# A change to a kernel

A Trainium2 kernel in raw Bass. Each change is traced through the code before it is run; then its result is given, and at the end why.

## The inputs

From the reference program:

~~~python
kernel_name = 'mk_macaron_d2_jaxref_r8_605f00'
~~~

The reference program's inputs, by name, type and shape:

~~~text
L0_attn_X: float32 [16, 512, 128]
L0_attn_W_Q: float32 [8, 128, 16]
L0_attn_W_K: float32 [8, 128, 16]
L0_attn_W_V: float32 [8, 128, 16]
L0_attn_W_G: float32 [128, 128]
L0_attn_W_O: float32 [128, 128]
L0_attn_gn_weight: float32 [128]
L0_attn_gn_bias: float32 [128]
L0_ffn_kernel: float32 [128, 128]
L0_ffn_bias: float32 [128]
L0_ffn_a: float32 [128, 16]
L0_ffn_b: float32 [16, 128]
L1_attn_Wq: float32 [128, 128]
L1_attn_Wk: float32 [128, 128]
L1_attn_Wv: float32 [256, 128]
L1_attn_Wg: float32 [256, 128]
L1_attn_Wo: float32 [128, 256]
L1_attn_gnorm_w: float32 [64]
L1_ffn_w_router: float32 [128]
L1_ffn_W1: float32 [128, 512]
L1_ffn_b1: float32 [512]
L1_ffn_W2: float32 [512, 128]
L1_ffn_b2: float32 [128]
~~~

## The kernel

This version passes the check below. Parts that the changes do not touch are left out, as marked.

~~~python
from contextlib import ExitStack
import numpy as np
import concourse.bass as bass
from concourse import mybir
ALU = mybir.AluOpType
ACT = mybir.ActivationFunctionType
AX = mybir.AxisListType
F32 = mybir.dt.float32
BF16 = mybir.dt.bfloat16
I32 = mybir.dt.int32
P = 128
NB, NT = 16, 4
S = NT * P
EPS = 1e-5
H0, E0 = 8, 16
H1, K1, V1 = 4, 32, 64
VF = H1 * V1
G = 4
FH = 512
NF = FH // P
TOPK = S // 2
# ... lines 22 to 24 left out
UNROLL = 4
LN_STEPS = ("stats", "mv", "sq", "ve", "rstd", "t", "xt")
YB, CB, X1, X2 = 4, 5, 6, 7
class Slot:
    def __init__(self, k, residue, count, landed):
        self.k, self.residue, self.count, self.landed = k, residue, count, landed
    def batch(self, d):
        return self.k + d
    def buf(self, d, n=2):
# ... lines 34 to 45 stand in the diff
        held = {}
        def at(scale, offset):
            if (scale, offset) not in held:
                held[scale, offset] = eng.snap(i * scale + offset)
            return held[scale, offset]
        def looped(k):
            run(k, Slot(i * UNROLL + k, k % UNROLL, lambda d: at(UNROLL, start + k + d + 1),
                        lambda d: at(8 * UNROLL, 16 * ((k + d) // 2 + 1))))
        for k in range(first, first + UNROLL):
            looped(k)
    for k in range(first + loops * UNROLL, last + 1):
        peeled(k)
def program(nc, x, xt_d, wq0, wk0, wv0, wg0, wo0, gnw, gnb, kern, bias, fa, fb,
            wq1, wk1, wv1, wg1, wo1, gcol, wr, w1, b1, w2, b2,
            ident_d, cen_d, tri_d, bd0_d, bd1_d, hm_d, rot0_d, rot1_d, blk_d, rs_d, out):
    with ExitStack() as ctx:
# ... lines 62 to 67 left out
        bd0 = sb("bd0", [P, P])
        bd1 = sb("bd1", [P, VF])
        hm = sb("hm", [P, 2])
        rot = sb("rot", [P, 2, 2 * S])
# ... lines 72 to 74 left out
        w_qkvg = sb("w_qkvg", [P, 4, P])
# ... lines 76 to 80 left out
        vmean = sb("vmean", [P, H0])
        w_ffn = sb("w_ffn", [P, P])
# ... lines 83 to 93 left out
        base = sb("base", [P, NB * S])
# ... lines 95 to 98 left out
        xtin = [sb(f"xtin{p}", [P, S]) for p in range(2)]
        xb = sb("xb", [P, NT, P])
        x1 = [sb(f"x1_{p}", [P, NT, P]) for p in range(4)]
        gate = [sb(f"gate{p}", [P, NT * VF]) for p in range(2)]
        x2 = sb("x2", [P, NT, P])
        x2b = sb("x2b", [P, NT, P])
# ... lines 105 to 108 left out
        ve = {n: sb(f"ve_{n}", [P, NT]) for n in ("ln_f1", "ln_f2", "ln_mod")}
        rstd = {n: sb(f"rstd_{n}", [P, NT]) for n in ("ln_f1", "ln_f2", "ln_mod")}
# ... lines 111 to 113 left out
        xt = {n: sb(f"xt_{n}", [P, NT, P]) for n in ("p", "c", "r")}
# ... lines 115 to 117 left out
        va = [sb(f"va{p}", [P, NT, H0, 32]) for p in range(2)]
# ... lines 119 to 125 left out
        grstd = sb("grstd", [P, 4 * H0])
        sq = sb("sq", [P, NT * VF])
        t2 = sb("t2", [P, NT * VF])
# ... lines 129 to 131 left out
        th = t2[:]
        PS = ctx.enter_context(nc.psum_tensor("ps", [P, 8 * BANK], F32))
        def bank(k, a=0, n=BANK):
            return PS[:, k * BANK + a:k * BANK + a + n]
        def by_head(v, c):
            w = v[:, c]
            return bass.AP(w.tensor, w.offset, [w.ap[0], [64, G], [48, 2], [1, E0]])
# ... lines 139 to 156 left out
        def wait(eng, name, count):
            if not isinstance(count, int) or count > 0:
                eng.wait_ge(s[name], count)
        block = ctx.enter_context(nc.Block())
        @block.sync
        def _(sp):
            def load_x(b, p):
                sp.dma_start(xin[p][:], x[bass.ds(b, 1)].rearrange("a (j p) n -> (a p) j n", p=P)) \
                    .then_inc(s[f"x_in{p}"], 16)
                sp.dma_start(xtin[p][:], xt_d[bass.ds(b, 1)].rearrange("a p n -> (a p) n")) \
                    .then_inc(s[f"xt_in{p}"], 16)
# ... lines 168 to 202 left out
            sp.wait_ge(s["prod"], NB)
            sp.dma_start(rot[:].rearrange("p a n -> p (a n)"), rot1_d).then_inc(s["rot_in"], 16)
            def store_x(b):
                sp.dma_start(out[bass.ds(b, 1)].rearrange("a (j p) n -> (a p) j n", p=P),
                             base[:, bass.ds(b * S, S)].rearrange("p (j n) -> p j n", j=NT)).then_inc(s["store"], 16)
# ... lines 208 to 213 left out
            sp.wait_ge(s["store"], 16 * NB)
# ... lines 215 to 217 left out
        def _(pe):
            def transpose4(st, src, k):
                for j in range(NT):
                    mm = nc.tensor.transpose(bank(k, j * P, P), src[:, j, :], ident[:])
                mm.then_inc(s[f"{st}_t"], 1)
            def tilewise(out_at, src, w, signal=None):
                for j in range(NT):
                    mm = nc.tensor.matmul(out_at(j), src[:, j, :], w, start=True, stop=True, skip_group_check=True)
                if signal:
                    mm.then_inc(s[signal], 1)
            def tiles(k, width=P):
                return lambda j: bank(k, j * width, width)
            def transpose_qk(k, count):
                wait(pe, "qkr", count)
                for q in range(2):
                    for j in range(NT):
                        mm = nc.tensor.transpose(bank(k + q, j * P, P), qkr[:, q, j, :], ident[:])
                mm.then_inc(s["tqk"], 1)
            def scores_a(pair):
                for c in pair:
                    for g in range(G):
                        rows = slice(32 * g, 32 * g + 32)
                        at = bank(g, (c % 2) * 2 * P, 2 * P).rearrange("p (e n) -> p e n", e=2)
                        mm = nc.tensor.matmul(at, qkt[rows, 1, c * P:(c + 1) * P], qm[rows, :, c * P:(c + 1) * P],
                                              start=(c == pair[0]), stop=True, skip_group_check=True)
                mm.then_inc(s["sc01" if pair[0] == 0 else "sc23"], 1)
            def scores_b():
                for c in range(NT):
                    for g in range(G):
                        rows = slice(32 * g, 32 * g + 32)
                        mm = nc.tensor.matmul(bank(g, c * P, P), qkt[rows, 1, c * P:(c + 1) * P],
                                              qkt[rows, 0, c * P:(c + 1) * P], start=(c == 0), stop=True,
                                              skip_group_check=True)
                mm.then_inc(s["sc01"], 1)
            def states_a(k, sl):
                for c in range(NT - 1):
                    at = bank(k, c * P, P).rearrange("p (g e n) -> p g e n", g=G, e=2)
                    mm = nc.tensor.matmul(at, qkr[:, 1, c, :], by_head(va[sl.buf(1)], c), start=True, stop=True,
                                          skip_group_check=True)
                mm.then_inc(s["state"], 1)
            def states_b(k, sl):
                for c in range(NT - 1):
                    mm = nc.tensor.matmul(bank(k, c * VF, VF), qkr[:, 1, c, :], vv[sl.buf(1)][:, c, :], start=True,
                                          stop=True, skip_group_check=True)
                mm.then_inc(s["state"], 1)
# ... lines 263 to 279 left out
            def attend_b(c, sl):
# ... lines 281 to 283 left out
                at = YB * BANK + c * VF
                if c:
                    nc.tensor.matmul(PS[:, at:at + VF], qkt[:, 0, c * P:(c + 1) * P], um[:, c - 1, :], start=True,
                                     stop=False, skip_group_check=True)
                for hd in range(H1):
                    mm = nc.tensor.matmul(PS[:, at + hd * V1:at + (hd + 1) * V1], sc[:, c, hd * P:(hd + 1) * P],
                                          vv[sl.buf(0)][:, c, hd * V1:(hd + 1) * V1], start=(c == 0 and hd == 0),
                                          stop=True, skip_group_check=True)
                mm.then_inc(s["y"] if c == NT - 1 else s[f"av{c}"], 1)
            def routed_up(f, k):
                nc.tensor.matmul(bank(k), w1_s[:, f, :], xt["r"][:].rearrange("p j n -> p (j n)"),
                                 start=True, stop=True).then_inc(s[f"h{f}"], 1)
            def routed_down(f, k, count):
                wait(pe, f"act{f}", count)
                if f == 0:
                    nc.tensor.matmul(bank(k), ones_b[:], bias_2[:].rearrange("p j n -> p (j n)"),
                                     start=True, stop=False, skip_group_check=True)
                for j in range(NT):
                    mm = nc.tensor.matmul(bank(k, j * P, P), hid[:, f, j * P:(j + 1) * P],
                                          w2_s[:, f, :], start=False, stop=(f == NF - 1 and j == NT - 1),
                                          skip_group_check=True)
                if f == NF - 1:
                    mm.then_inc(s["mod"], 1)
# ... lines 307 to 311 left out
            nc.tensor.matmul(bank(5, 0, VF), cen, w_g1[:], start=True, stop=True)
            pe.wait_ge(s["w_step"], W_VALUE)
            nc.tensor.matmul(bank(2), cen, w_qkvg[:].rearrange("p a n -> p (a n)"), start=True, stop=True)
            pe.wait_ge(s["w_step"], W_KERNEL)
            nc.tensor.matmul(bank(3, 0, P), cen, w_ffn[:], start=True, stop=True).then_inc(s["w_pe"], 1)
            pe.wait_ge(s["w_late"], 16 * N_LATE)
            pe.wait_ge(s["w_step"], W_STEPS)
            pe.wait_ge(s["w_pool"], W_POOL)
            def score_rows(n0):
                pe.wait_ge(s["k_dve"], n0 + 2)
# ... lines 322 to 356 stand in the diff
                    transpose4("ln_ret", x1[sl.buf(1, 4)], CB)
                if score:
# ... lines 359 to 366 stand in the diff
                    wait(pe, "gy", old)
                    for j in range(NT):
                        mm = nc.tensor.transpose(bank(CB, j * P, P), t2[:, j * P:(j + 1) * P], ident[:])
# ... lines 370 to 415 stand in the diff
                        for j in range(NT):
                            mm = nc.tensor.transpose(bank(X1 + k, j * P, P),
                                                     t2[:, j * VF + k * P:j * VF + (k + 1) * P], ident[:])
                    mm.then_inc(s["tg"], 1)
                if score:
                    attend_b(0, sl)
                if complete:
                    wait(pe, "gt", old)
                    for j in range(NT):
                        for k in range(2):
                            mm = nc.tensor.matmul(bank(X1, j * P, P), gt[:, k, j * P:(j + 1) * P], w_o1[:, k, :],
                                                  start=(k == 0), stop=(k == 1), skip_group_check=True)
                    mm.then_inc(s["wo"], 1)
                if prepare:
                    if score:
                        wait(pe, "msk3", now)
                    wait(pe, "x1", new)
                    transpose4("ln_ret", x1[sl.buf(1, 4)], 0)
                if score:
                    attend_b(1, sl)
                    attend_b(2, sl)
                if prepare:
                    wait(pe, "ln_ret_xt", new)
                    tilewise(tiles(2), xt["p"], w_qkv1[:, 0:P])
# ... lines 440 to 464 stand in the diff
                    wait(pe, "act1", old)
                    routed_up(3, 0)
                    if prepare:
                        wait(pe, "qm", new)
                    if not score:
# ... lines 470 to 475 stand in the diff
                    nc.tensor.matmul(bank(4, 0, 1), blkb[:], rankb.bitcast(BF16)[:, 0:1],
                                     start=True, stop=True).then_inc(s["k_pe"], 1)
                pe.wait_ge(s["k_dve"], n0 + K_STEPS - 1)
# ... lines 479 to 488 stand in the diff
            def copy_xt(st, dst, k, count):
                wait(act, f"{st}_t", count)
                nc.scalar.copy(dst[:].rearrange("p j n -> p (j n)"), bank(k)).then_inc(s[f"{st}_xt"], 1)
            def hidden(f, k, count):
                wait(act, f"h{f}", count)
                nc.scalar.activation(hid[:, f, :], bank(k), ACT.Gelu_apprx_tanh,
                                     bias=b1_s[:, f:f + 1]).then_inc(s[f"act{f}"], 1)
            def store_y(k, b, count):
                wait(act, "mod", count)
                nc.scalar.copy(yall[:, bass.ds(b * S, S)], bank(k)).then_inc(s["ystore"], 1)
            def normalise(count):
                wait(act, "nmr", count)
                for j in range(NT):
                    last = nc.scalar.activation(h[:, j, :], x2[:, j, :], ACT.Identity, bias=nmr[:, j:j + 1],
                                                scale=rstd["ln_mod"][:, j:j + 1])
                last.then_inc(s["ln_mod_xn"], 1)
            def masked_q(k, e):
                return nc.scalar.activation(qm[:, e, :], bank(k), ACT.Copy, scale=hm[:, e:e + 1])
# ... lines 507 to 517 left out
            act.wait_ge(s["w_pool"], 1)
            nc.scalar.activation(gve[:, 0:1], mhalf[:, 0:1], ACT.Gelu_apprx_tanh)
            act.wait_ge(s["w_pe"], 1)
# ... lines 521 to 534 stand in the diff
                    wait(act, "tg", old)
                    nc.scalar.copy(gt[:, 0, :], bank(CB)).then_inc(s["gt"], 1)
# ... lines 537 to 573 stand in the diff
                    wait(act, "tg", old)
                    nc.scalar.copy(gt[:].rearrange("p k n -> p (k n)"), PS[:, X1 * BANK:(X2 + 1) * BANK]) \
                        .then_inc(s["gt"], 1)
                if prepare:
# ... lines 578 to 583 stand in the diff
                    for j in range(NT):
                        last = nc.scalar.activation(vv[sl.buf(1)][:, j, :], bank(j // 2, (j % 2) * VF, VF), ACT.Copy,
                                                    scale=r_new[:, 1, j:j + 1])
                    last.then_inc(s["v"], 1)
                if score:
                    wait(act, "y", now)
                    nc.scalar.activation(sq[:], PS[:, YB * BANK:(YB + 2) * BANK], ACT.Square).then_inc(s["sq"], 1)
                if prepare:
                    wait(act, "g_mm", new)
                    for j in range(NT):
                        last = nc.scalar.activation(th[:, j * VF:(j + 1) * VF], bank(X1, j * VF, VF), ACT.Tanh,
# ... lines 595 to 615 stand in the diff
                for j in range(NT):
                    y = yall[:, bass.ds(i * 2 * S + S + j * P, P)]
                    last = nc.scalar.activation(y, y, ACT.Copy, scale=wcol[:, bass.ds(i * 2 * NT + NT + j, 1)])
                last.then_inc(s["weighted"], 1)
        @block.gpsimd
        def _(pool):
            def root(st, count):
                wait(pool, f"{st}_ve", count)
                nc.gpsimd.tensor_tensor(rstd[st][:], ve[st][:], mhalf[:, 0:NT], ALU.pow).then_inc(s[f"{st}_rstd"], 1)
            def root_ret(sl):
                wait(pool, "ln_ret_ve", sl.count(1))
                v = ve_ret[sl.buf(1, 4)][:].rearrange("p (a j) -> p a j", a=1).to_broadcast((P, 2, NT))
                nc.gpsimd.tensor_tensor(r_ret[sl.buf(1, 4)][:], v, powers[:], ALU.pow).then_inc(s["ln_ret_rstd"], 1)
            def group_root(n, count):
                wait(pool, "gve", count)
                nc.gpsimd.tensor_tensor(grstd[:, 0:n], gve[:, 0:n], mhalf[:, 0:n], ALU.pow) \
                    .then_inc(s["grstd"], 1)
# ... lines 633 to 640 left out
            def router_product(count):
                wait(pool, "ln_mod_xn", count)
                nc.gpsimd.tensor_tensor(rp[:], h[:], tiles_of(wr_b), ALU.mult).then_inc(s["rprod"], 1)
            def input_bias(sl, d):
                wait(pool, f"x_in{sl.buf(d)}", sl.landed(d))
                nc.gpsimd.tensor_tensor(xb[:], xin[sl.buf(d)][:], tiles_of(bias_b), ALU.add).then_inc(s["xb"], 1)
# ... lines 647 to 650 left out
            nc.gpsimd.memset(powers[:, 1, :], -1.0).then_inc(s["w_pool"], 1)
            pool.wait_ge(s["w_step"], 1)
            nc.gpsimd.partition_all_reduce(amax[:, 1:2], amax[:, 0:1], P, bass.bass_isa.ReduceOp.max) \
# ... lines 654 to 663 stand in the diff
                    wait(pool, "yn", old)
                    y4 = t2[:, 0:S].rearrange("p (j n) -> p j n", j=NT)
# ... lines 666 to 671 stand in the diff
                if prepare:
                    root_ret(sl)
                if complete:
# ... lines 675 to 686 stand in the diff
                if complete:
                    root("ln_mod", old)
                    router_product(old)
                if score:
                    group_root(4 * H1, now)
                if prepare:
                    sum_states(VF, new)
            pool.wait_ge(s["w_pool"], W_POOL)
# ... lines 695 to 702 stand in the diff
                nc.gpsimd.tensor_tensor(base[:, at], base[:, at], yall[:, at], ALU.add).then_inc(s["out_pool"], 1)
        @block.vector
        def _(dve):
            def variance(st, src, dst, count):
                for j in range(NT):
                    last = nc.vector.bn_stats(st6[st][:, j, :], src[:, j, :])
                last.then_inc(s[f"{st}_stats"], 1)
# ... lines 710 to 713 left out
                if st == "ln_mod":
# ... lines 715 to 722 left out
            def negative_mean(count):
                wait(dve, "ln_mod_rstd", count)
                nc.vector.scalar_tensor_tensor(nmr[:], mv["ln_mod"][:, 0, :], -0.5, rstd["ln_mod"][:], ALU.mult,
                                               ALU.mult).then_inc(s["nmr"], 1)
            def flat(ap):
                return ap.rearrange("p j n -> p (j n)")
            def scaled_sum(k, r, src, dst, done, signal, count):
                wait(dve, done, count)
                for j in range(NT):
                    last = nc.vector.scalar_tensor_tensor(dst[:, j, :], bank(k, j * P, P), r[:, j:j + 1], src[:, j, :],
                                                          ALU.mult, ALU.add)
                last.then_inc(s[signal], 1)
                wait(dve, signal, count)
            def products(k, count):
                wait(dve, "qk", count)
                qk = PS[:, k * BANK:(k + 2) * BANK]
                swapped = qk.rearrange("p (m e) -> p m e", e=2)[:, :, ::-1]
                nc.vector.tensor_tensor(ra[:], qk, rot[:, 0], ALU.mult)
                nc.vector.tensor_tensor(rb[:].rearrange("p (m e) -> p m e", e=2), swapped,
                                        rot[:, 1].rearrange("p (m e) -> p m e", e=2), ALU.mult) \
                    .then_inc(s["prod"], 1)
# ... lines 744 to 747 left out
            def causal_a(c, sl):
                wait(dve, "sc01" if c < 2 else "sc23", sl.count(0))
                src = PS[:, 0:G * BANK].rearrange("p (b n) -> p b n", b=G)[:, :, (c % 2) * 2 * P:(c % 2 + 1) * 2 * P]
                nc.vector.tensor_tensor(sc[:, c].rearrange("p (b e n) -> p b e n", b=G, e=2),
                                        src.rearrange("p b (e n) -> p b e n", e=2),
                                        tri[:].rearrange("p (b e n) -> p b e n", b=1, e=1).to_broadcast((P, G, 2, P)),
                                        ALU.mult).then_inc(s[f"msk{c}"], 1)
            def causal_b(c, sl):
                wait(dve, "sc01", sl.count(0))
                src = PS[:, 0:G * BANK].rearrange("p (b n) -> p b n", b=G)[:, :, c * P:(c + 1) * P]
                nc.vector.tensor_tensor(sc[:, c, 0:G * P].rearrange("p (b n) -> p b n", b=G), src,
                                        tri[:].rearrange("p (b n) -> p b n", b=1).to_broadcast((P, G, P)),
                                        ALU.mult).then_inc(s[f"msk{c}"], 1)
            def mask_states(k, width, bd, count):
                wait(dve, "state", count)
                nc.vector.tensor_tensor(um[:, :, 0:width],
# ... lines 764 to 772 stand in the diff
                nc.vector.tensor_reduce(scol[:, bass.ds(b * NT, NT)], rp[:], AX.X, ALU.add) \
                    .then_inc(s["score"], 1)
            def head_sums(heads, width, sl):
# ... lines 776 to 781 left out
                ln = ve_ret[sl.buf(0, 4)][:].rearrange("p (j a) -> p j a", a=1).to_broadcast((P, NT, heads))
# ... lines 783 to 791 left out
            def combine(b, dst, signal):
                for j in range(NT):
                    at = b * S + j * P
                    last = nc.vector.scalar_tensor_tensor(
                        dst[:, j, :], yall[:, bass.ds(at, P)], wcol[:, bass.ds(b * NT + j, 1)],
                        base[:, bass.ds(at, P)], ALU.mult, ALU.add)
                last.then_inc(s[signal], 1)
            def block_input(b, p, count):
                combine(b, x1[p], "x1")
                wait(dve, "x1", count)
                variance("ln_ret", x1[p], ve_ret[p], count)
            def input_statistics(p, landed, count):
                wait(dve, f"x_in{p}", landed)
                variance("ln_f1", xin[p], ve["ln_f1"], count)
            input_statistics(0, 16, 1)
            steps = [0]
            def step(ins):
                steps[0] += 1
                ins.then_inc(s["w_step"], 1)
# ... lines 811 to 813 left out
            wv = w_qkvg[:, 2, :].rearrange("p (h e) -> p h e", h=H0)
            step(nc.vector.tensor_reduce(vmean[:], wv, AX.X, ALU.add))
            step(nc.vector.tensor_scalar(vmean[:], vmean[:], -1.0 / E0, None, ALU.mult))
            step(nc.vector.tensor_tensor(wv, wv, vmean[:].rearrange("p (h a) -> p h a", a=1)
                                         .to_broadcast((P, H0, E0)), ALU.add))
# ... lines 819 to 827 left out
            step(nc.vector.tensor_scalar(w_ffn[:], kern_s, amax[:, 3:4], big_round, ALU.mult, ALU.add))
            step(nc.vector.tensor_scalar(w_ffn[:], w_ffn[:], -big_round, 7.0, ALU.add, ALU.min))
            step(nc.vector.tensor_scalar(w_ffn[:], w_ffn[:], -8.0, amax[:, 2:3], ALU.max, ALU.mult))
            dve.wait_ge(s["w_pe"], 2)
            step(nc.vector.tensor_tensor(w_ffn[:], w_ffn[:], bank(1, 0, P), ALU.add))
            step(nc.vector.tensor_scalar(w_ffn[:], w_ffn[:], 0.5, None, ALU.mult))
# ... lines 834 to 844 left out
            step(nc.vector.tensor_copy(w_ffn[:], bank(3, 0, P)))
            step(nc.vector.tensor_copy(w_qkvg[:, 0:3, :].rearrange("p a n -> p (a n)"), bank(2, 0, 3 * P)))
            step(nc.vector.tensor_scalar(w_qkvg[:, 3, :], bank(2, 3 * P, P), 0.5, None, ALU.mult))
# ... lines 848 to 888 stand in the diff
                    rotate(new)
                    wait(dve, "tanh", new)
# ... lines 891 to 904 stand in the diff
                        causal_b(c, sl)
# ... lines 906 to 919 stand in the diff
                    wait(dve, "tanh", new)
                    nc.vector.scalar_tensor_tensor(gate[sl.buf(1)][:], th[:], 1.0, PS[:, X1 * BANK:(X2 + 1) * BANK],
                                                   ALU.add, ALU.mult).then_inc(s["gate"], 1)
                if complete:
# ... lines 924 to 935 stand in the diff
                    n[0] += 1
                    ins.then_inc(s["k_dve"], 1)
                    dve.wait_ge(s["k_dve"], n[0])
                dve.wait_ge(s["score"], total)
                step(nc.vector.tensor_copy(srep, scol[:].rearrange("p (b j a) -> p j b a", j=NT, a=1)
                                           .to_broadcast((P, NT, NB, REP))))
# ... lines 942 to 972 left out
                w3 = wcol[:].rearrange("p (b j) -> p j b", j=NT)
                m3 = bank(3).rearrange("p (j b r) -> p j b r", j=NT, b=NB)[:, :, :, 0]
                step(nc.vector.tensor_tensor(w3, m3, w3, ALU.mult))
# ... lines 976 to 987 stand in the diff
                b = i * 2
                combine(b, base[:, bass.ds(b * S, S)].rearrange("p (j n) -> p j n", j=NT), "out_dve")
W_VALUE = 4
# ... lines 991 to 995 left out
def tables():
    f = np.float32
    pos = np.arange(S, dtype=f)
# ... lines 999 to 1008 left out
    gam = (f(1) - np.exp(np.linspace(np.log(1 / 32), np.log(1 / 64), H0).astype(f))).astype(np.float64)
    mid = pos.astype(np.float64) - S / 2
    r0 = np.zeros((2, S, 2, H0, E0))
# ... lines 1012 to 1018 left out
    r1 = np.zeros((2, S, 2, H1, K1))
# ... lines 1020 to 1023 left out
    def rot(r):
        return np.stack([lay(r[a, :, q].reshape(S, P)) for a in range(2) for q in range(2)], axis=1).reshape(P, -1).astype(f)
# ... lines 1026 to 1063 left out
~~~

## The check

Each version is built for the chip and then run in the instruction-level simulator with its race detector on. The run must end, and the outputs must be finite and agree with the reference within bounds. A version can fail by a data race, a semaphore race, a deadlock, NaN or inf, wrong values, a read of memory that it has not written, or a refusal by the build. The simulator fills memory that was never written with NaN and refuses most reads of bytes that still belong to an earlier tile. The race detector takes semaphore waits and drains, with what follows from them, as order. Queue order serves between TensorE's matmuls and transposes, except in the row-tile case below; on another engine it does not order a compute instruction's write after an earlier compute instruction's read, whatever the distance. It also counts as data races, when nothing orders them, two engines on one PSUM bank and 32-partition quadrant, reads included; two matmuls from different row tiles of one tiling mode into one bank and quadrant; and two Pool instructions in which different Q7 cores both read or both write the same 16 partitions, the cores being counted from each operand's start partition. A wait on an engine's compute instruction covers its earlier compute instructions. Most reads of SBUF or PSUM bytes last written under another tensor's name are refused, padding included.

## Change 1, to the kernel above

~~~diff
--- before.py
+++ after.py
@@ -34,12 +34,13 @@
         return (self.residue + d) % n
 def ahead(sl):
     return not isinstance(sl.k, int) or sl.k + 2 < NB
-def run_slots(eng, slot, start, last):
+def run_slots(eng, slot, start, first, last):
     def run(k, sl):
-        slot(sl, prepare=k + 1 < NB, score=0 <= k < NB, complete=1 <= k <= NB, route=k >= 2)
+        slot(sl, prepare=k + 1 < NB, score=0 <= k < NB, complete=1 <= k <= NB, route=2 <= k <= NB + 1,
+             finish=k >= 3)
     def peeled(k):
         run(k, Slot(k, k % UNROLL, lambda d: start + k + d + 1, lambda d: 16 * ((k + d) // 2 + 1)))
-    first, loops = 2, (NB - 4) // UNROLL
+    loops = (NB - 2 - first) // UNROLL
     for k in range(-1, first):
         peeled(k)
     with eng.Fori(0, loops) as i:
@@ -322,35 +323,29 @@
                 for j in range(NT):
                     mm = nc.tensor.transpose(bank(3, j * P, P), srep_f[:, j * P:(j + 1) * P], ident[:])
                 mm.then_inc(s["k_pe"], 1)
-            def slot_a(sl, prepare, score, complete, route):
-                now, new, old, done = sl.count(0), sl.count(1), sl.count(-1), sl.count(-2)
+            def slot_a(sl, prepare, score, complete, route, finish):
+                now, new, old, done, last = (sl.count(d) for d in (0, 1, -1, -2, -3))
+                if prepare:
+                    wait(pe, f"xt_in{sl.buf(1)}", sl.landed(1))
+                    wait(pe, "x3", done)
+                    tilewise(tiles(CB), xtin[sl.buf(1)][:].rearrange("p (j n) -> p j n", j=NT), w_ffn[:], "ffn1")
                 if score:
                     wait(pe, "qm", now)
                     wait(pe, "gate", now)
                     wait(pe, "um", now)
-                wait(pe, "ystore", sl.count(-3))
-                if score:
+                    wait(pe, "act3", last)
                     scores_a((0, 1))
-                wait(pe, "ln_mod_xt", done)
-                if prepare:
-                    wait(pe, f"xt_in{sl.buf(1)}", sl.landed(1))
-                    tilewise(tiles(CB), xtin[sl.buf(1)][:].rearrange("p (j n) -> p j n", j=NT), w_ffn[:], "ffn1")
-                if route:
-                    routed_up(0, X1)
-                    routed_up(1, X2)
+                if finish:
+                    for f in range(NF - 1):
+                        routed_down(f, X1, last)
+                if score:
+                    wait(pe, "msk1", now)
+                    scores_a((2, 3))
+                if finish:
+                    routed_down(3, X1, last)
                 if score:
                     wait(pe, "yn", old)
                     attend_a(0, sl)
-                if route:
-                    wait(pe, "act0", done)
-                    routed_up(2, X1)
-                if score:
-                    wait(pe, "msk1", now)
-                    scores_a((2, 3))
-                if route:
-                    wait(pe, "act1", done)
-                    routed_up(3, X2)
-                if score:
                     attend_a(1, sl)
                 if prepare:
                     wait(pe, "x1", new)
@@ -359,8 +354,7 @@
                     attend_a(2, sl)
                 if prepare:
                     wait(pe, "ln_ret_xt", new)
-                    if route:
-                        wait(pe, "act3", done)
+                    wait(pe, "ystore", last)
                     tilewise(tiles(X1), xt["p"], w_qkvg[:, 0, :])
                     tilewise(tiles(X2), xt["p"], w_qkvg[:, 1, :], "qk")
                 if complete:
@@ -370,46 +364,54 @@
                     mm.then_inc(s["tg"], 1)
                 if score:
                     attend_a(3, sl)
+                if route:
+                    wait(pe, "ln_mod_xn", done)
+                    wait(pe, "act3", last)
+                    transpose4("ln_mod", h, 2)
                 if prepare:
                     tilewise(tiles(0), xt["p"], w_qkvg[:, 2, :], "v_mm")
-                    tilewise(tiles(1), xt["p"], w_qkvg[:, 3, :], "g_mm")
                 if complete:
                     wait(pe, "gt", old)
                     tilewise(tiles(CB), gt[:, 0, :].rearrange("p (j n) -> p j n", j=NT), w_o0[:], "wo")
-                if route:
-                    if not complete:
-                        score_rows(0)
-                    routed_down(0, 2, done)
-                    routed_down(1, 2, done)
+                if prepare:
+                    tilewise(tiles(1), xt["p"], w_qkvg[:, 3, :], "g_mm")
                 if score:
                     wait(pe, "ycopy", now)
                     for j in range(NT):
                         mm = nc.tensor.transpose(bank(YB, j * P, P), yt[:, j * P:(j + 1) * P], ident[:])
                     mm.then_inc(s["ytok"], 1)
+                if route:
+                    wait(pe, "ln_mod_xt", done)
+                    if not complete:
+                        score_rows(0)
+                    routed_up(0, 0 if not prepare else 3)
                 if complete:
                     wait(pe, "x2", old)
                     transpose4("ln_f2", x2, CB)
                 if route:
-                    routed_down(2, 2, done)
+                    routed_up(1, 2)
                 if complete:
                     wait(pe, "ln_f2_xt", old)
                     tilewise(tiles(CB), xt["c"], w_ffn[:], "ffn2")
-                if route:
-                    routed_down(3, 2, done)
                 if prepare:
                     transpose_qk(X1, new)
+                if route:
+                    wait(pe, "act0", done)
+                    routed_up(2, 0 if not prepare else 3)
+                if prepare:
                     wait(pe, "v", new)
-                    states_a(3, sl)
-                if complete:
-                    wait(pe, "ln_mod_xn", old)
-                    transpose4("ln_mod", h, CB)
-            def slot_b(sl, prepare, score, complete, route):
+                    states_a(0, sl)
+                if route:
+                    wait(pe, "act1", done)
+                    routed_up(3, 2)
+            def slot_b(sl, prepare, score, complete, route, finish):
                 now, new, old = sl.count(0), sl.count(1), sl.count(-1)
                 wait(pe, "ystore", sl.count(-2))
                 if score:
                     wait(pe, "qm", now)
+                    scores_b()
+                if score:
                     wait(pe, "um", now)
-                    scores_b()
                 if complete:
                     wait(pe, "gy", old)
                     for k in range(2):
@@ -440,25 +442,20 @@
                     tilewise(tiles(3), xt["p"], w_qkv1[:, P:2 * P], "qk")
                 if score:
                     attend_b(3, sl)
+                if complete:
+                    wait(pe, "ln_mod_xn", old)
+                    transpose4("ln_mod", h, X1)
                 if prepare:
                     tilewise(tiles(0, VF), xt["p"], w_qkv1[:, 2 * P:], "v_mm")
-                    wait(pe, "x2", old)
+                    wait(pe, "ln_mod_xt", old)
                     tilewise(tiles(X1, VF), xt["p"], w_g1[:], "g_mm")
-                if complete:
-                    wait(pe, "ln_mod_xn", old)
-                    if prepare:
-                        wait(pe, "v", new)
-                    transpose4("ln_mod", h, 0)
-                if prepare:
-                    transpose_qk(2, new)
+                    wait(pe, "v", new)
                 if complete:
                     wait(pe, "ln_mod_xt", old)
                     routed_up(0, 1)
                     routed_up(1, 0)
                 if prepare:
-                    wait(pe, "gate", new)
-                    wait(pe, "v", new)
-                    states_b(X1, sl)
+                    transpose_qk(2, new)
                 if complete:
                     wait(pe, "act0", old)
                     routed_up(2, 1)
@@ -470,6 +467,9 @@
                         score_rows(K_STEPS)
                     for f in range(NF):
                         routed_down(f, 2, old)
+                if prepare:
+                    wait(pe, "gate", new)
+                    states_b(X1, sl)
             def topk(n0):
                 for r in range(ROUNDS):
                     pe.wait_ge(s["k_dve"], n0 + K_HEAD + K_ROUND * r + K_ROUND - 1)
@@ -479,10 +479,10 @@
                 for j in range(NT):
                     mm = nc.tensor.transpose(bank(3, j * P, P), msk_a[:, j * P:(j + 1) * P], ident[:])
                 mm.then_inc(s["k_pe"], 1)
-            run_slots(pe, slot_a, 0, NB + 1)
+            run_slots(pe, slot_a, 0, 3, NB + 2)
             topk(0)
             pe.wait_ge(s["k_dve"], K_STEPS)
-            run_slots(pe, slot_b, NB, NB)
+            run_slots(pe, slot_b, NB, 2, NB)
             topk(K_STEPS)
         @block.scalar
         def _(act):
@@ -521,14 +521,14 @@
             nc.scalar.copy(faT, PS[0:16, 0:P]).then_inc(s["w_act"], 1)
             act.wait_ge(s["w_late"], 16 * N_LATE)
             act.wait_ge(s["w_zero"], 2)
-            def slot_a(sl, prepare, score, complete, route):
-                now, new, old, done = sl.count(0), sl.count(1), sl.count(-1), sl.count(-2)
+            def slot_a(sl, prepare, score, complete, route, finish):
+                now, new, old, done, last = (sl.count(d) for d in (0, 1, -1, -2, -3))
                 r_new = r_ret[sl.buf(1, 4)]
-                if route:
-                    hidden(0, X1, done)
-                    hidden(1, X2, done)
-                    hidden(2, X1, done)
-                    hidden(3, X2, done)
+                up = 3 if prepare else 0
+                if route:
+                    normalise(done)
+                if finish:
+                    store_y(X1, sl.batch(-3), last)
                 if prepare:
                     copy_xt("ln_ret", xt["p"], CB, new)
                 if complete:
@@ -537,37 +537,40 @@
                 if score:
                     wait(act, "y", now)
                     nc.scalar.copy(yt[:], bank(YB)).then_inc(s["ycopy"], 1)
-                if complete:
-                    copy_xt("ln_f2", xt["c"], CB, old)
+                if route:
+                    copy_xt("ln_mod", xt["r"], 2, done)
                 if prepare:
                     wait(act, "v_mm", new)
                     wait(act, "ln_ret_rstd", new)
                     for j in range(NT):
-                        last = nc.scalar.activation(by_head(va[sl.buf(1)], j),
-                                                    bank(0, j * P, P).rearrange("p (g e n) -> p g e n", g=G, e=2),
-                                                    ACT.Copy, scale=r_new[:, 1, j:j + 1])
-                    last.then_inc(s["v"], 1)
+                        ins = nc.scalar.activation(by_head(va[sl.buf(1)], j),
+                                                   bank(0, j * P, P).rearrange("p (g e n) -> p g e n", g=G, e=2),
+                                                   ACT.Copy, scale=r_new[:, 1, j:j + 1])
+                    ins.then_inc(s["v"], 1)
                 if score:
                     wait(act, "ytok", now)
                     nc.scalar.activation(sq[:, 0:S], bank(YB), ACT.Square).then_inc(s["sq"], 1)
+                if complete:
+                    copy_xt("ln_f2", xt["c"], CB, old)
+                if route:
+                    hidden(0, up, done)
                 if prepare:
                     wait(act, "g_mm", new)
                     for j in range(NT):
-                        last = nc.scalar.activation(th[:, j * P:(j + 1) * P], bank(1, j * P, P), ACT.Tanh,
-                                                    scale=r_new[:, 0, j:j + 1])
-                    last.then_inc(s["tanh"], 1)
-                if complete:
-                    normalise(old)
+                        ins = nc.scalar.activation(th[:, j * P:(j + 1) * P], bank(1, j * P, P), ACT.Tanh,
+                                                   scale=r_new[:, 0, j:j + 1])
+                    ins.then_inc(s["tanh"], 1)
+                if route:
+                    hidden(1, 2, done)
                 if prepare:
                     wait(act, "tqk", new)
                     nc.scalar.copy(qkt[:].rearrange("p q n -> p (q n)"), PS[:, X1 * BANK:(X2 + 1) * BANK])
                     masked_q(X1, 0)
                     masked_q(X1, 1).then_inc(s["qm"], 1)
-                if complete:
-                    copy_xt("ln_mod", xt["r"], CB, old)
-                if route:
-                    store_y(2, sl.batch(-2), done)
-            def slot_b(sl, prepare, score, complete, route):
+                if route:
+                    hidden(2, up, done)
+                    hidden(3, 2, done)
+            def slot_b(sl, prepare, score, complete, route, finish):
                 now, new, old = sl.count(0), sl.count(1), sl.count(-1)
                 r_new = r_ret[sl.buf(1, 4)]
                 if complete:
@@ -578,6 +581,7 @@
                     copy_xt("ln_ret", xt["p"], 0, new)
                 if complete:
                     normalise(old)
+                    copy_xt("ln_mod", xt["r"], X1, old)
                 if prepare:
                     wait(act, "v_mm", new)
                     wait(act, "ln_ret_rstd", new)
@@ -595,21 +599,22 @@
                                                     scale=r_new[:, 0, j:j + 1])
                     last.then_inc(s["tanh"], 1)
                 if complete:
-                    copy_xt("ln_mod", xt["r"], 0, old)
+                    hidden(0, 1, old)
+                    hidden(1, 0, old)
                 if prepare:
                     wait(act, "tqk", new)
                     nc.scalar.copy(qkt[:].rearrange("p q n -> p (q n)"), PS[:, 2 * BANK:4 * BANK]).then_inc(s["qm"], 1)
                 if complete:
-                    for f in range(NF):
-                        hidden(f, (1, 0, 1, 0)[f], old)
+                    hidden(2, 1, old)
+                    hidden(3, 0, old)
                     store_y(2, sl.batch(-1), old)
             def sigmoid(total):
                 act.wait_ge(s["score"], total)
                 nc.scalar.activation(wcol[:], scol[:], ACT.Tanh, scale=0.5).then_inc(s["k_act"], 1)
-            run_slots(act, slot_a, 0, NB + 1)
+            run_slots(act, slot_a, 0, 3, NB + 2)
             sigmoid(NB)
             act.wait_ge(s["k_dve"], K_STEPS)
-            run_slots(act, slot_b, NB, NB)
+            run_slots(act, slot_b, NB, 2, NB)
             sigmoid(2 * NB)
             act.wait_ge(s["k_dve"], 2 * K_STEPS)
             with act.Fori(0, NB // 2) as i:
@@ -654,10 +659,8 @@
                 .then_inc(s["w_pool"], 1)
             for v in va:
                 nc.gpsimd.memset(v[:], 0.0).then_inc(s["w_zero"], 1)
-            def slot_a(sl, prepare, score, complete, route):
+            def slot_a(sl, prepare, score, complete, route, finish):
                 now, new, old, done = sl.count(0), sl.count(1), sl.count(-1), sl.count(-2)
-                if route:
-                    router_product(done)
                 if prepare:
                     root("ln_f1", new)
                 if complete:
@@ -666,6 +669,8 @@
                     nc.gpsimd.tensor_tensor(y4, y4, tiles_of(gnw_b), ALU.mult).then_inc(s["ynw"], 1)
                     wait(pool, "ynw", old)
                     nc.gpsimd.tensor_tensor(y4, y4, tiles_of(gnb_b), ALU.add).then_inc(s["ynb"], 1)
+                if route:
+                    router_product(done)
                 if ahead(sl):
                     wait(pool, "x1", new)
                     input_bias(sl, 2)
@@ -675,12 +680,13 @@
                     root("ln_f2", old)
                     wait(pool, "x2", old)
                     nc.gpsimd.tensor_tensor(x2b[:], x2[:], tiles_of(bias_b), ALU.add).then_inc(s["x2b"], 1)
+                if score:
+                    group_root(4 * H0, now)
+                if complete:
                     root("ln_mod", old)
-                if score:
-                    group_root(4 * H0, now)
                 if prepare:
                     sum_states(P, new)
-            def slot_b(sl, prepare, score, complete, route):
+            def slot_b(sl, prepare, score, complete, route, finish):
                 now, new, old = sl.count(0), sl.count(1), sl.count(-1)
                 if prepare:
                     root_ret(sl)
@@ -695,8 +701,8 @@
             pool.wait_ge(s["w_step"], W_STEPS)
             pool.wait_ge(s["w_late"], 16 * N_LATE)
             input_bias(Slot(-1, 3, None, lambda d: 16), 1)
-            run_slots(pool, slot_a, 0, NB + 1)
-            run_slots(pool, slot_b, NB, NB)
+            run_slots(pool, slot_a, 0, 3, NB + 2)
+            run_slots(pool, slot_b, NB, 2, NB)
             with pool.Fori(0, NB // 2) as i:
                 at = bass.ds(i * 2 * S + S, S)
                 pool.wait_ge(s["weighted"], pool.snap(i + 1))
@@ -764,9 +770,9 @@
                                         PS[:, k * BANK:k * BANK + 3 * width].rearrange("p (c n) -> p c n", c=3),
                                         bd[:].rearrange("p (a n) -> p a n", a=1).to_broadcast((P, 3, width)),
                                         ALU.mult).then_inc(s["um"], 1)
-            def keep_base(sl):
-                wait(dve, "ln_mod_xn", sl.count(-1))
-                nc.vector.scalar_tensor_tensor(base[:, bass.ds(sl.batch(-1) * S, S)], flat(h[:]), 0.5,
+            def keep_base(b, count):
+                wait(dve, "ln_mod_xn", count)
+                nc.vector.scalar_tensor_tensor(base[:, bass.ds(b * S, S)], flat(h[:]), 0.5,
                                                flat(x2[:]), ALU.mult, ALU.add).then_inc(s["base"], 1)
             def router_sum(b, count):
                 wait(dve, "rprod", count)
@@ -848,41 +854,39 @@
             step(nc.vector.tensor_copy(w_qkv1[:], bank(4)))
             step(nc.vector.tensor_scalar(w_g1[:], bank(5, 0, VF), 0.5, None, ALU.mult))
             assert steps[0] == W_STEPS, steps[0]
-            def slot_a(sl, prepare, score, complete, route):
-                now, new, old, done = sl.count(0), sl.count(1), sl.count(-1), sl.count(-2)
+            def slot_a(sl, prepare, score, complete, route, finish):
+                now, new, old, done = (sl.count(d) for d in (0, 1, -1, -2))
                 x_new, x_old = x1[sl.buf(1, 4)], x1[sl.buf(-1, 4)]
                 if score:
                     causal_a(0, sl)
+                    causal_a(1, sl)
                 if complete:
                     head_norm(H0, E0, old)
-                if score:
-                    causal_a(1, sl)
+                if route:
+                    negative_mean(done)
                 if prepare:
                     wait(dve, "xb", new)
                     wait(dve, "ln_f1_rstd", new)
                     scaled_sum(CB, rstd["ln_f1"], xb, x_new, "ffn1", "x1", new)
-                if route:
-                    router_sum(sl.batch(-2), done)
                 if score:
                     causal_a(2, sl)
+                    causal_a(3, sl)
                 if complete:
                     wait(dve, "ynb", old)
                     nc.vector.tensor_tensor(t2[:, 0:S], t2[:, 0:S], gate[sl.buf(-1)][:, 0:S], ALU.mult) \
                         .then_inc(s["gy"], 1)
-                if score:
-                    causal_a(3, sl)
                 if prepare:
                     variance("ln_ret", x_new, ve_ret[sl.buf(1, 4)], new)
-                if complete:
+                if route:
+                    keep_base(sl.batch(-2), done)
+                if prepare:
+                    products(X1, new)
+                if ahead(sl):
+                    input_statistics(sl.buf(2), sl.landed(2), sl.count(2))
+                if complete:
+                    wait(dve, "base", done)
                     scaled_sum(CB, r_ret[sl.buf(-1, 4)][:, 0, :], x_old, x2, "wo", "x2", old)
                     variance("ln_f2", x2, ve["ln_f2"], old)
-                if prepare:
-                    products(X1, new)
-                if complete:
-                    wait(dve, "x2b", old)
-                    wait(dve, "ln_f2_rstd", old)
-                    scaled_sum(CB, rstd["ln_f2"], x2b, x2, "ffn2", "x3", old)
-                    variance("ln_mod", x2, ve["ln_mod"], old)
                 if score:
                     head_sums(H0, E0, sl)
                 if prepare:
@@ -891,14 +895,16 @@
                     nc.vector.scalar_tensor_tensor(gate[sl.buf(1)][:, 0:S], th[:, 0:S], 1.0, bank(1),
                                                    ALU.add, ALU.mult).then_inc(s["gate"], 1)
                 if complete:
-                    negative_mean(old)
-                if prepare:
-                    mask_states(3, P, bd0, new)
-                if ahead(sl):
-                    input_statistics(sl.buf(2), sl.landed(2), sl.count(2))
-                if complete:
-                    keep_base(sl)
-            def slot_b(sl, prepare, score, complete, route):
+                    wait(dve, "x2b", old)
+                    wait(dve, "ln_f2_rstd", old)
+                    scaled_sum(CB, rstd["ln_f2"], x2b, x2, "ffn2", "x3", old)
+                if prepare:
+                    mask_states(0, P, bd0, new)
+                if complete:
+                    variance("ln_mod", x2, ve["ln_mod"], old)
+                if route:
+                    router_sum(sl.batch(-2), done)
+            def slot_b(sl, prepare, score, complete, route, finish):
                 now, new, old = sl.count(0), sl.count(1), sl.count(-1)
                 if score:
                     for c in range(NT):
@@ -906,14 +912,14 @@
                 if complete:
                     scaled_sum(X1, r_ret[sl.buf(-1, 4)][:, 0, :], x1[sl.buf(-1, 4)], x2, "wo", "x2", old)
                     variance("ln_mod", x2, ve["ln_mod"], old)
+                if complete:
+                    negative_mean(old)
                 if prepare:
                     products(2, new)
-                if complete:
-                    negative_mean(old)
                 if prepare:
                     rotate(new)
                 if complete:
-                    keep_base(sl)
+                    keep_base(sl.batch(-1), old)
                 if score:
                     head_sums(H1, V1, sl)
                 if prepare:
@@ -924,12 +930,14 @@
                     router_sum(sl.batch(-1), old)
                 if ahead(sl):
                     block_input(sl.batch(2), sl.buf(2, 4), sl.count(2))
-                if prepare:
-                    mask_states(X1, VF, bd1, new)
-                if score:
+                if score:
+                    if prepare:
+                        wait(dve, "gate", new)
                     head_norm(H1, V1, now)
                     wait(dve, "yn", now)
                     nc.vector.tensor_tensor(t2[:], t2[:], gate[sl.buf(0)][:], ALU.mult).then_inc(s["gy"], 1)
+                if prepare:
+                    mask_states(X1, VF, bd1, new)
             def topk(n0, total, pes, act_done):
                 n = [n0]
                 def step(ins):
@@ -976,12 +984,12 @@
                 dve.wait_ge(s["ystore"], total)
                 assert n[0] - n0 == K_STEPS, n[0] - n0
             dve.wait_ge(s["w_late"], 16 * N_LATE)
-            run_slots(dve, slot_a, 0, NB + 1)
+            run_slots(dve, slot_a, 0, 3, NB + 2)
             dve.wait_ge(s["base"], NB)
             topk(0, NB, 0, 1)
             dve.wait_ge(s["rot_in"], 16)
             block_input(0, 0, NB + 1)
-            run_slots(dve, slot_b, NB, NB)
+            run_slots(dve, slot_b, NB, 2, NB)
             dve.wait_ge(s["base"], 2 * NB)
             topk(K_STEPS, 2 * NB, ROUNDS + 2, 2)
             with dve.Fori(0, NB // 2) as i:
~~~

### Trace

1. Hunks, in order.
   - `run_slots`: takes `first`, adds `finish` (k >= 3), bounds `route` to 2..NB+1.
   - PE `slot_a`: ffn1 leads in bank 5. routed_down moves one slot later into bank 6. The ln_mod transpose moves to bank 2, routed_up to banks 3 (or 0) and 2, states to bank 0.
   - PE `slot_b`: the `um` wait goes below `scores_b`. The ln_mod transpose goes to bank 6. `transpose_qk` moves after the first two routed_up, and `states_b` goes to the end.
   - ACT: normalise, ln_mod copy, hidden and store_y are moved; `last` becomes `ins` in slot_a loops.
   - Pool: `router_product` and `group_root` are moved.
   - DVE: `keep_base(b, count)`, `negative_mean`, `router_sum`, statistics, masks and head_norm are reordered. A `base` wait and a `gate` wait are added.
   - Calls: slot_a uses (0, 3, NB+2), slot_b uses (NB, 2, NB).

2. Trip counts. For slot_a, `loops = (16-2-3)//4 = 2`: peeled -1..2, looped 3..10, peeled 11..18. For slot_b, 12//4 = 3: looped 2..13, peeled 14..16. Flags for looped k = 3..6 are all true and stay true to k=10. Landed adds 32 per trip, which is 16 per two batches, so it agrees. Counts at k=-1 reach -3, and `wait` skips those. `store_y` at k=3..18 covers batches 0..15: 16 `ystore` increments, matching `dve.wait_ge(s["ystore"], total)`. `last` is consumed before the loops, and these now use `ins`, so no name is clobbered.

3. Bank 5 in slot_a. Does ffn1 overwrite ffn2 before DVE reads it? At k=2, `wait(pe, "x3", done)` is 1, the x3 of slot 1. At k=0 and 1 the last occupant was the ln_ret transpose, and `ln_ret_xt` was waited in the previous slot. At k=15 no ffn1 runs; the next writer waits `gy` old, and that DVE instruction follows x3 of slot 14. Closed.

4. Banks 0 to 3 at `scores_a((0, 1))`. Bank 0 holds states (DVE reads, `um` now). Bank 1 holds g_mm (`gate` now). Banks 2 and 3 hold routed_up, whose last reader is hidden(3); `act3` last covers hidden(2). The pair (2,3) waits `msk1`. Each row group g has its own bank, so row tiles do not share one. Later, bank 2 is rewritten by `transpose4("ln_mod", h, 2)` after `attend_a(3)`. Its mask wait is in left-out lines, but the old v_mm into bank 0 had the same position and the same need. `ln_mod_xt` precedes routed_up(1, 2), `act0` precedes up 2, `act1` precedes up 3, and `v` precedes states into bank 0. Without prepare `up` is 0: PE and ACT use the same condition. At k=16 and 17 bank 0 was last read by hidden(2), before the awaited `act3`.

5. Bank 6. routed_down f=0 starts the group after `qm` now, so the qk transposes have been read. scores_a between the downs uses other banks, so its start flag does not clear these written bits; the Trainium skill's PSUM page limits the clearing to the bank and quadrants. `wait(pe, "ystore", last)` stands before qkv rewrites bank 6. At k=15 and later that wait is gone with prepare: can routed_down of slot 16 overwrite bank 6 under store_y of slot 15? PE waits `ln_mod_xt` done in slot 15, and ACT issues that copy after store_y; a wait covers earlier instructions. Slot 18 is covered likewise by slot 17.

6. Life of h, x2, nmr and rstd, of which x2 and rstd are now held into the next slot. DVE writes x2 at slot k, ACT normalises at k+1, and keep_base waits `ln_mod_xn`; then `wait(dve, "base", done)` stands before the x2 overwrite. The next nmr is written after that base wait. rstd is rewritten by Pool after `ln_mod_ve`, which follows the same chain. h is rewritten after nmr of the next slot; DVE reaches it only after router_sum (`rprod`), keep_base and, on ACT itself, `ln_mod_t`. All three readers are covered.

7. hid and xt["r"]. hidden(0) of slot k overwrites hid read by routed_down in the same slot: ACT has waited `mod` in store_y. copy_xt into xt["r"] follows hidden(3) of the previous slot, which waited `h3`. Closed.

8. Deadlock in slot_a, middle k=5. DVE: masks 0 and 1, head_norm, nmr, x1, masks 2 and 3, gy. PE: ffn1, scores, downs on earlier acts, attend. ACT: normalise, store_y, ln_ret, gt, ycopy, ln_mod copy, v, sq. PE gives ln_mod_t before v_mm, and ytok after ycopy. DVE then does base, products, input statistics, x2, head_sums, rotate; PE waits `x2` before transpose_qk, and x2 precedes rotate. ACT tanh waits only g_mm and hidden(0) on h0, both earlier on PE. x3 needs ffn2, which precedes transpose_qk. mask_states needs states, after `act0` and `v`. Pool's group_root precedes root ln_mod, as head_sums precedes that variance. No cycle appears.

9. Tail of slot_a. At k=17 complete is false, so score_rows(0) waits `k_dve` 2. Scores of batch 15 need normalise and router_product of slot 17; neither waits for PE after score_rows. ACT's store_y there waits a `mod` issued earlier. The sigmoid still follows PE's rest, as before. The remaining topk lines are left out; the concurrent routed banks are 0, 2 and 6, apart from printed banks 3 and 4.

10. slot_b. Does scores_b without `um` hit states? States are in banks 6 and 7; scores use 0 to 3, freed by `qm`, `ystore` and the acts. Bank 6 is next written after `gy` or ln_ret-side work, past the `um` wait. The ln_mod transpose in bank 6 follows `ln_mod_xn`, hence x2; g_mm waits `ln_mod_xt`. routed_up waits `v`. routed_down into bank 2 still follows `wait(pe, "qm", new)`. states_b waits `gate`.

11. DVE order in slot_b without `um` ahead of sc01. keep_base reads x2, and the next x2 write waits `wo`, which PE issues after `gy`, later than keep_base on DVE. head_norm writes t2 after `wait(dve, "gate", new)`, so th is read first. mask_states waits `state` from PE's end; those PE waits are acts, qm and gate, all earlier, so the order is free of a cycle. At k=-1, `ln_mod_xt` old is 15, already met.

12. Weighing. No operand changes engine legality, and no new buffer appears. The riskiest new access is the shared single x2 carried across a slot, closed by `wait(dve, "base", done)` and the nmr chain. Left-out helpers and topk scratch leave some doubt. The forecast is that the version passes.

Verdict before the run: it passes the check (chance of passing: 79 in 100).

### Result

The version passed the check. It also gave the right result on a Trainium2 chip.

## Why change 1 passed

A near version failed with a data race:

~~~text
RaceCondition: Single-core race (core 0)
WRITE(t2) without proper synchronization with prior op READ(t2) which is DVE instruction #1667, but this WRITE is only synchronized with DVE instructions through #1666.
Prior Instruction I-7058 : DVE TensorScalarPtr wait:S[tanh]>=32 out=[dt.float32@gate1_set:[[1024, 128], [1, 1024]]] in=[dt.float32@t2_set:[[1024, 128], [1, 1024]], 1, dt.float32@ps_set+3072:[[4096, 128], [1, 1024]]] op0=AluOpType.add reverse0=False op1=AluOpType.mult reverse1=False apply_transpose=False is_tensor_scalar_addr=False is_scalar_tensor_tensor=True is_tensor_tensor_scan=False negate_second_output=False  update:S[gate]++1
[cut]
~~~

From that version to this one:

~~~diff
--- before.py
+++ after.py
@@ -932,4 +932,6 @@
                     block_input(sl.batch(2), sl.buf(2, 4), sl.count(2))
                 if score:
+                    if prepare:
+                        wait(dve, "gate", new)
                     head_norm(H1, V1, now)
                     wait(dve, "yn", now)
~~~

The place most easily broken is `t2` in `slot_b`. `th = t2[:]`, so the DVE gate product reads the bytes that the printed block around `head_norm` next writes. The check's rule decides: outside TensorE, queue order does not order a compute instruction's write after an earlier compute instruction's read.

Before the change, `mask_states` stood ahead of `head_norm`. It waited for `state`, which PE raised after `wait(pe, "gate", new)`, so the read was covered. The change puts `mask_states` after `head_norm`; `if prepare: wait(dve, "gate", new)` takes over that protection.

The near version differs by those two lines alone. Its message names the READ of `t2` by DVE #1667, with `gate1` as output and `tanh>=32`. In `slot_b`, `new` is 16 + k + 2, so 32 means k = 14, and `sl.buf(1)` is 1 there. That is the last slot with `prepare` and the first where `ahead(sl)` is false. Earlier slots run `block_input`, whose `wait(dve, "x1", count)` also covers the gate read. At k = 14 only `router_sum` lies between, and its printed wait is on Pool's `rprod`.

The writing instruction is cut from the message; it is likely in `head_norm`, whose body is left out. The effect of the missing wait on a chip was not run.

The trace in hindsight. Step 11 decided it: it quoted `wait(dve, "gate", new)` and gave the right reason, that `th` is read before `head_norm` writes `t2`. It did not notice that `block_input` covers every slot before k = 14, so the line matters there. Step 12 named the `base` wait as the riskiest place; the near run points to the `gate` wait instead. No step's conclusion is false, but the word "only" in step 8 is: before tanh ACT also runs `copy_xt("ln_f2", xt["c"], CB, old)`, which waits for a PE transpose issued after `wait(pe, "x2", old)`. That makes no cycle, since `x2` comes before the tanh wait on DVE and that transpose comes before `transpose_qk` on PE. Steps 4 and 9 rested partly on left-out lines (the mask waits inside `attend_a`, the rest of `topk`), and step 6 on the unseen rest of `variance`. The pass settles those doubts for the check, and the right result on the chip agrees.

To carry over. When a change moves a DVE step whose wait also covered an earlier DVE read, find what now orders the next write to that buffer, and test it in the peeled slots where optional work such as `block_input` drops out.
